# A change to a kernel

A Trainium2 kernel in raw Bass. Each change is traced through the code before it is run; then its result is given, and at the end why.

## The inputs

From the reference program:

~~~python
kernel_name = 'mk_prb_d4_jaxref_r8_1af2cd'
~~~

The reference program's inputs, by name, type and shape:

~~~text
L0_attn_x: float32 [8, 256, 128]
L0_attn_norm_w: float32 [128]
L0_attn_A_w: float32 [128, 128]
L0_attn_A_b: float32 [128]
L0_attn_B_w: float32 [128, 128]
L0_attn_C_w: float32 [128, 128]
L0_attn_D_w: float32 [128, 128]
L0_attn_out_w: float32 [128, 128]
L0_attn_out_b: float32 [128]
L0_ffn_gate_w: float32 [128, 8]
L0_ffn_Wg: float32 [8, 128, 352]
L0_ffn_Wu: float32 [8, 128, 352]
L0_ffn_Wd: float32 [8, 352, 128]
L0_ffn_Sg: float32 [128, 176]
L0_ffn_Su: float32 [128, 176]
L0_ffn_Sd: float32 [176, 128]
L1_attn_W_write: float32 [128, 128]
L1_attn_W_read: float32 [128, 128]
L1_attn_W_alpha: float32 [1, 128]
L1_attn_W_beta: float32 [1, 128]
L1_attn_A_log: float32 [1]
L1_attn_dt_bias: float32 [1]
L1_ffn_wqkv: float32 [2, 128, 1536]
L1_ffn_q_scale: float32 [2, 64]
L1_ffn_k_scale: float32 [2, 64]
L1_ffn_wo: float32 [2, 512, 128]
L1_ffn_ln_g: float32 [2, 128]
L1_ffn_ln_b: float32 [2, 128]
L1_ffn_w1: float32 [2, 128, 682]
L1_ffn_b1: float32 [2, 682]
L1_ffn_w2: float32 [2, 341, 128]
L1_ffn_b2: float32 [2, 128]
L2_attn_Wc_down: float32 [128, 64]
L2_attn_Wq_up: float32 [64, 128]
L2_attn_Wkv_up: float32 [64, 16]
L2_attn_Wc_proj: float32 [128, 128]
L2_ffn_Wqkv: float32 [6, 128, 3072]
L2_ffn_q_scale: float32 [6, 64]
L2_ffn_k_scale: float32 [6, 64]
L2_ffn_Wo: float32 [6, 1024, 128]
L2_ffn_ln_g: float32 [6, 128]
L2_ffn_ln_b: float32 [6, 128]
L2_ffn_W1: float32 [6, 128, 682]
L2_ffn_b1: float32 [6, 682]
L2_ffn_W2: float32 [6, 341, 128]
L2_ffn_b2: float32 [6, 128]
L3_attn_gamma: float32 [128]
L3_attn_beta: float32 [128]
L3_attn_Wq: float32 [128, 128]
L3_attn_Wk: float32 [128, 128]
L3_attn_Wv: float32 [128, 128]
L3_attn_Wr: float32 [128, 128]
L3_attn_u_bias: float32 [16, 8]
L3_attn_v_bias: float32 [16, 8]
L3_attn_Wo: float32 [128, 128]
L3_attn_bo: float32 [128]
L3_attn_rel_pos_emb: float32 [1251, 128]
L3_ffn_gate_w: float32 [128, 8]
L3_ffn_gate_up_w: float32 [8, 128, 512]
L3_ffn_down_w: float32 [8, 256, 128]
~~~

## The kernel

This version passes the check below. Parts that the changes do not touch are left out, as marked.

~~~python
from contextlib import ExitStack
import numpy as np
import concourse.bass as bass
from concourse import mybir
from concourse.alu_op_type import AluOpType as ALU
F32 = mybir.dt.float32
ACT = mybir.ActivationFunctionType
AX = mybir.AxisListType
P = 128
BATCH, LEN, DIM = 8, 256, 128
TOK = BATCH * LEN
BANK = 512
CH = TOK // BANK
TILES = TOK // P
# ... lines 15 to 18 left out
        self.nc, self.ctx, self.dram = nc, ctx, dram
        self.psum = ctx.enter_context(nc.psum_tensor("psum", [P, 8, BANK], F32))
# ... lines 21 to 26 left out
class Stage:
    count = 0
    def __init__(self, core):
        self.nc, self.core = core.nc, core
        self.ctx = ExitStack()
        self.sems = {}
        Stage.count += 1
        self.tag = f"s{Stage.count}"
    def __enter__(self):
        return self
    def __exit__(self, *args):
        self.ctx.close()
    def sb(self, name, shape):
        return self.ctx.enter_context(self.nc.sbuf_tensor(f"{self.tag}_{name}", shape, F32))
    def sem(self, name):
        if name not in self.sems:
            self.sems[name] = self.ctx.enter_context(self.nc.semaphore(f"{self.tag}_{name}"))
        return self.sems[name]
    def block(self):
        return self.nc.Block(no_gpsimd_drain=True)
    def clear(self):
        nums = sorted(s.num for s in self.sems.values())
        first = last = nums[0]
        for n in nums[1:] + [None]:
            if n != last + 1:
                self.nc.gpsimd.sem_clear(range(first, last + 1))
                first = n
            last = n
        self.nc.all_engine_barrier(sem_only=True)
def cols(i, width, size=None):
    return bass.ds(i * width, size or width)
def over(ap, *dims):
    return bass.AP(ap.tensor, ap.offset, [list(ap.ap[0])] + [list(d) for d in dims])
def load(core, names):
    nc, psum = core.nc, core.psum
    with Stage(core) as st:
        sem = st.sem
# ... lines 64 to 91 left out
                                 core.c["ident"][:, :]).then_inc(sem("turned"), 1)
# ... lines 93 to 99 left out
    nc, psum = core.nc, core.psum
    with Stage(core) as st:
        sem = st.sem
# ... lines 103 to 108 left out
                                 core.c["ident"][:, :]).then_inc(sem("turned"), 1)
# ... lines 110 to 120 left out
                    sp.dma_start(dst, rows[:, 4 * c:4 * c + 4, :]).then_inc(sem("stored"), 16)
                sp.wait_ge(sem("stored"), 16 * CH)
        st.clear()
def norm_programs(core, st, src, dst, eps, gain=None, bias=None, shift=False):
    nc, psum = core.nc, core.psum
    sem = st.sem
# ... lines 127 to 143 left out
                      start=True, stop=True).then_inc(sem("spread"), 1)
# ... lines 145 to 167 left out
                              ALU.subtract).then_inc(sem("centred"), 1)
        def norm(c):
            dve.wait_ge(sem("spread"), c + 1)
# ... lines 171 to 177 left out
            dve.wait_ge(sem("centred"), CH)
            dve.wait_ge(sem("std"), c + 1)
            dve.reciprocal(rstd[:, cols(c, 4)], rstd[:, cols(c, 4)]).then_inc(sem("inverse"), 1)
            dve.wait_ge(sem("inverse"), c + 1)
# ... lines 182 to 193 left out
            act.wait_ge(sem("centred"), c + 1)
# ... lines 195 to 203 left out
    def gpsimd(pool):
        pool.memset(ones[:, :], 1.0).then_inc(sem("ones"), 1)
    return tensor, vector, gpsimd, scalar, add_bias
def layernorm(core, src, dst, eps, gain=None, bias=None):
# ... lines 208 to 221 left out
    nc, psum = core.nc, core.psum
    with Stage(core) as st:
        sem = st.sem
        sq, diagonal, xr, part, residual = (
            st.sb(n, [P, CH, BANK]) for n in ("sq", "diagonal", "xr", "part", "residual"))
# ... lines 227 to 245 left out
                    act.wait_ge(sem("products"), 4 * g + 1)
# ... lines 247 to 249 left out
                    act.wait_ge(sem("products"), 4 * g + 3)
# ... lines 251 to 253 left out
                    act.wait_ge(sem("products"), 4 * g + 4)
# ... lines 255 to 269 left out
                              stop=True).then_inc(sem("spread"), 1)
                def project_out(g):
                    pe.wait_ge(sem("gated"), g + 1)
                    pe.matmul(psum[:, g, :], w[:, 4, :], h[:, g % 2, :], start=True, stop=True).then_inc(sem("out"), 1)
# ... lines 274 to 279 left out
                                  stop=True).then_inc(sem("products"), 1)
# ... lines 281 to 293 left out
                    dve.wait_ge(sem("spread"), g + 1)
# ... lines 295 to 298 left out
                    dve.wait_ge(sem("residual"), g + 1)
                    dve.scalar_tensor_tensor(core.x[:, cols(g, BANK)], psum[:, g, :], out_b, residual[:, g, :],
                                             ALU.add, ALU.add).then_inc(sem("done"), 1)
                for g in range(CH):
                    dve.tensor_tensor(residual[:, g, :], core.x[:, cols(g, BANK)], core.xn[:, cols(g, BANK)],
                                      ALU.add).then_inc(sem("residual"), 1)
                    dve.wait_ge(sem("d"), g + 1)
                    dve.wait_ge(sem("products"), 4 * g + 2)
# ... lines 307 to 322 left out
    nc, psum, dram = core.nc, core.psum, core.dram
# ... lines 324 to 326 left out
        sem = st.sem
# ... lines 328 to 331 left out
        top = st.sb("top", [P, TILES])
# ... lines 333 to 345 left out
                pe.wait_ge(sem("weights"), 1)
# ... lines 347 to 382 left out
                                  ALU.mult).then_inc(sem("weights"), 1)
# ... lines 384 to 392 left out
                sp.dma_start(core.comb_d, combT[:, :]).then_inc(sem("stored"), 16)
                sp.wait_ge(sem("stored"), 16)
        st.clear()
    with Stage(core) as st:
        sem = st.sem
# ... lines 398 to 423 left out
                        pe.wait_ge(sem("weighed"), units.index((j, buf, c)) + 1)
# ... lines 425 to 457 left out
                                      ALU.mult).then_inc(sem("weighed"), 1)
# ... lines 459 to 521 left out
def delta_rule(core):
    nc, psum = core.nc, core.psum
    C = 64
    NC = BANK // C
    NT = BANK // P
    with Stage(core) as st:
        sem = st.sem
        wide = lambda n: st.sb(n, [P, NT, P])
        flat = lambda t: t[:, :, :].rearrange("p t n -> p (t n)")
        bank = lambda i: psum[:, i, :].rearrange("p (t n) -> p t n", t=NT)
        sq, norm, rk, wk, beta, z, soft, cum, dec, tail = (
            wide(n) for n in ("sq", "norm", "rk", "wk", "beta", "z", "soft", "cum", "dec", "tail"))
        wks, wkd, wkt, rkd, xb, ncum = (wide(n) for n in ("wks", "wkd", "wkt", "rkd", "xb", "ncum"))
        LT, T, N, TD, ND, TO, NO, intraT = (wide(n) for n in ("LT", "T", "N", "TD", "ND", "TO", "NO", "intraT"))
        T2, N2, T4, N4, N8, X1, X2, X3, X4 = (wide(n) for n in ("T2", "N2", "T4", "N4", "N8", "X1", "X2", "X3", "X4"))
        Q, QT, Z1, Z2, PP, R = (wide(n) for n in ("Q", "QT", "Z1", "Z2", "PP", "R"))
        wkd_t, wkt_t, vsc, U, WT, vn, oT = (wide(n) for n in ("wkd_t", "wkt_t", "vsc", "U", "WT", "vn", "oT"))
        S = st.sb("S", [P, 2, P])
# ... lines 540 to 572 left out
                    act.activation(flat(N), psum[:, 6, :], ACT.Copy).then_inc(sem("N"), 1)
# ... lines 574 to 617 left out
                    pe.wait_ge(sem("N"), 1)
# ... lines 619 to 675 left out
                    pe.wait_ge(sem("oT"), 1)
# ... lines 677 to 689 left out
                    dve.reciprocal(flat(norm), flat(norm)).then_inc(sem("inverse"), 1)
                    dve.wait_ge(sem("inverse"), 1)
# ... lines 692 to 695 left out
                    dve.memset(wk2[:, :, 0:1], 0.0).then_inc(sem("wk"), 1)
                    dve.tensor_copy(wk2[:, :, 1:LEN], rk2[:, :, 0:LEN - 1]).then_inc(sem("wk"), 1)
# ... lines 698 to 708 left out
                    dve.wait_ge(sem("wk"), 2)
# ... lines 710 to 731 left out
                    dve.wait_ge(sem("N"), 1)
# ... lines 733 to 776 left out
                                    psum[:, 4:6, 0:LEN]).then_inc(sem("oT"), 1)
                    dve.tensor_tensor(flat(z), core.x[:, cols(g, BANK)], x_g, ALU.add).then_inc(sem("residual"), 1)
                    dve.wait_ge(sem("residual"), 1)
                    dve.wait_ge(sem("projected"), 1)
                    dve.tensor_tensor(core.x[:, cols(g, BANK)], psum[:, 0, :], flat(z), ALU.add).then_inc(sem("done"), 1)
            st.clear()
def mlp(core, w, prefetch):
    psum = core.psum
    with Stage(core) as st:
        sem = st.sem
# ... lines 787 to 829 left out
                                   bias=w["cols"][:, nic + ic:nic + ic + 1]).then_inc(sem("gelu"), 1)
                    if ic == 0 and c + 1 < CH:
                        add_bias(act, c + 1)
            def residual(dve, c):
                dve.wait_ge(sem("down"), (c + 1) * nic)
                y = core.y[:, cols(c, BANK)]
                dve.scalar_tensor_tensor(y, psum[:, 4 + c, :], w["cols"][:, 2 * nic:2 * nic + 1], y,
                                         ALU.add, ALU.add).then_inc(sem("out"), 1)
# ... lines 838 to 845 left out
                    dve.scalar_tensor_tensor(hid[:, k % 2, :], psum[:, 2 + k % 2, :], w["cols"][:, ic:ic + 1],
                                             gel[:, k % 2, :], ALU.add, ALU.mult).then_inc(sem("hidden"), 1)
# ... lines 848 to 851 left out
def local_attention(core, st, heads, window, wqkv, wo, tab, mask):
    nc, psum = core.nc, core.psum
    DH, W, KW = 64, window, 2 * window
    G = heads // 8
# ... lines 856 to 860 left out
    sem = st.sem
    units = [(b, g, t) for b in range(BATCH) for g in range(G) for t in range(2)]
    N = len(units)
    PER = 2 * G
    Q, K, V, TURN, SCORES, OUT = 0, 1, 2, 3, 4, 6
    FLIPS = 1 if narrow else 2
    BF16, I32 = mybir.dt.bfloat16, mybir.dt.int32
    MAGIC, NEWTON = 0x5F3759DF, 14
# ... lines 869 to 881 left out
    mx = st.sb("mx", [P, 2, 8])
    sp = st.sb("sp", [P, 2, 8 * KW])
    prT = st.sb("prT", [P, 2, FLIPS * BANK])
    inv = st.sb("inv", [P, 2, 8])
    o = st.sb("o", [P, 2, BANK])
    oT = st.sb("oT", [P, 2, 4, LEN])
# ... lines 888 to 890 left out
    square_sum, product = (st.sb(n, [P, 32])[:, :] for n in ("square_sum", "product"))
    TL, XL, OL = 3, 5, 6
# ... lines 893 to 901 left out
    def tensor(pe):
        ident = core.c["ident"]
        def bank_free(kind, u):
            i = turns.index((kind, u))
            if i:
                pe.wait_ge(*evicted(*turns[i - 1]))
# ... lines 908 to 923 left out
        def turn_probs(u, i):
            pe.wait_ge(sem("centred"), u + 1)
            bank_free(("probs", "probs2")[i], u)
            for j in range(4):
                mm = pe.transpose(psum[:, TURN, cols(j, P)], sp[:, u % 2, cols(4 * i + j, P)], ident[:, :])
            mm.then_inc(sem("probs_turned"), 1)
# ... lines 930 to 936 left out
        def scores(u):
# ... lines 938 to 948 left out
        def weigh(u):
# ... lines 950 to 955 left out
            for j in range(4):
                for w in range(NW):
                    for e in range(2):
                        src = va if w % 2 == 1 else vb
                        at = (2 * j + e) * (DH + 1)
                        rows, key = slice(0, P), (2 * j + e) * P
                        if narrow:
                            at = ((w // 2) * 4 + j) * (DH + 1)
                            rows, key = slice(DH * e, DH * e + DH), j * P
# ... lines 965 to 969 left out
        def turn_out(u):
            pe.wait_ge(sem("o"), u + 1)
            bank_free("out", u)
            for j in range(4):
                mm = pe.transpose(psum[:, TURN, cols(j, P)], o[:, u % 2, cols(j, P)], ident[:, :])
            mm.then_inc(sem("o_turned"), 1)
        def project_out(j):
            g = units[2 * j][1]
            pe.wait_ge(sem("oT"), 2 * j + 2)
            for i in range(4):
                mm = pe.matmul(psum[:, V, 0:LEN], wo[:, 4 * g + i, :], oT[:, j % 2, i, :],
                               start=(i == 0), stop=(i == 3))
            mm.then_inc(sem("out"), 1)
        for s in range(N + OL):
            new, turned, old, done = s < N, 0 <= s - TL < N, 0 <= s - XL < N, 0 <= s - OL < N
# ... lines 985 to 1032 left out
    def sync(sp_):
        for u, (b, g, t) in enumerate(units):
            r = u % RING
            done = sem(f"vb{r}")
# ... lines 1037 to 1054 left out
    def scalar(act):
# ... lines 1056 to 1060 left out
        def exps(u, i):
            act.wait_ge(sem("probs_turned"), FLIPS * u + i + 1)
            if u >= 2:
                act.wait_ge(sem("weighed"), u - 1)
            act.activation(prT[:, u % 2, cols(i, BANK)], psum[:, TURN, :], ACT.Exp,
                           scale=8.0).then_inc(sem("probs"), 1)
# ... lines 1067 to 1079 left out
        def keep_v(u):
# ... lines 1081 to 1088 left out
            for c in range(2):
                for e in range(2):
                    last = act.activation(
# ... lines 1092 to 1102 left out
        def shift(b):
# ... lines 1104 to 1106 left out
            act.activation(hT[half:, b % 2, 1:LEN], core.y[half:, bass.ds(b * LEN, LEN - 1)],
                           ACT.Copy).then_inc(sem("shifted"), 1)
# ... lines 1109 to 1126 left out
    def gpsimd(pool):
        pool.memset(kT[:, :, :, 0:W], 0.0).then_inc(sem("k_pad"), 1)
        pool.memset(va[:, :, :].rearrange("p r (h d) -> p r h d", d=DH + 1)[:, :, :, DH:], 1.0).then_inc(sem("v_ones"), 1)
        def add(u, kind, name):
            pool.wait_ge(sem(("q_rotated", "k_rotated")[kind]), u + 1)
            pool.tensor_tensor(cs[:, kind, u % 3, :], cs[:, kind, u % 3, :], sn[:, kind, u % 2, :],
                               ALU.add).then_inc(sem(name), 1)
        def newton(j):
# ... lines 1135 to 1139 left out
            pool.tensor_scalar(y.bitcast(I32), square_sum.bitcast(I32), -0.5, float(MAGIC), ALU.mult,
                               ALU.add).then_inc(sem("step"), 1)
            for i in range(3):
                at = NEWTON * j + 2 + 4 * i
                pool.wait_ge(sem("step"), at)
                pool.tensor_tensor(product, y, y, ALU.mult).then_inc(sem("step"), 1)
                pool.wait_ge(sem("step"), at + 1)
                pool.tensor_tensor(product, product, square_sum, ALU.mult).then_inc(sem("step"), 1)
                pool.wait_ge(sem("step"), at + 2)
                pool.tensor_scalar(product, product, -0.5, 1.5, ALU.mult, ALU.add).then_inc(sem("step"), 1)
                pool.wait_ge(sem("step"), at + 3)
                pool.tensor_tensor(y, y, product, ALU.mult).then_inc(sem("step"), 1)
# ... lines 1152 to 1171 left out
    def vector(dve):
# ... lines 1173 to 1175 left out
        dve.tensor_copy(ident16[:, :], core.c["ident"][:, :]).then_inc(sem("band"), 1)
        for w in range(NW):
            rows = slice(W * w, W * w + W)
            for t in range(2):
                dve.tensor_copy(band[rows, t, :], mask[rows, W * w:W * w + KW]).then_inc(sem("band"), 1)
        dve.wait_ge(sem("band"), 1 + 2 * NW)
        dve.memset(band[0:W, 0, 0:W], NEG).then_inc(sem("band"), 1)
        zeros = [(slice(DH * e, DH * e + W), VW // 2) for e in range(2)] if narrow else [(slice(0, half), VW)]
        for rows, width in zeros:
            last = dve.memset(vb[rows, :, 0:width].rearrange("p (r t) n -> p r t n", t=2)[:, :, 0, :], 0.0)
        last.then_inc(sem("v_zeros"), 1)
        def rotate(u, kind, part):
            bank = (Q, K)[kind]
            t, hd = units[u][2], DH // 2
            x = psum[:, bank, :].rearrange("p (h d) -> p h d", h=8)
            if part == 0:
                dve.wait_ge(sem(("q_squared", "k_squared")[kind]), u + 1)
                if u >= 3:
                    dve.wait_ge(sem(("q_unit", "k_unit")[kind]), u - 2)
                if u >= 2:
                    dve.wait_ge(sem(("q_sum", "k_sum")[kind]), u - 1)
                dve.tensor_tensor(cs[:, kind, u % 3, :].rearrange("p (h d) -> p h d", h=8), x,
                                  over(tab[:, t, 2 * kind, :], [0, 8], [1, DH]), ALU.mult)
                return
            y = sn[:, kind, u % 2, :].rearrange("p (h d) -> p h d", h=8)
            swapped = bass.AP(x.tensor, x.offset + hd, [list(x.ap[0]), [DH, 8], [-hd, 2], [1, hd]])
            dve.tensor_tensor(y.rearrange("p h (f d) -> p h f d", f=2), swapped,
                              over(tab[:, t, 2 * kind + 1, :], [0, 8], [hd, 2], [1, hd]),
                              ALU.mult).then_inc(sem(("q_rotated", "k_rotated")[kind]), 1)
        def norms(u, kind):
            dve.tensor_reduce(ss[:, (u // 2) % 2, u % 2, 8 * kind:8 * kind + 8], sq[:, kind, :].rearrange("p (h d) -> p h d", h=8),
                              AX.X, ALU.add).then_inc(sem(("q_summed", "k_summed")[kind]), 1)
        def bank_scores():
            return psum[:, SCORES:SCORES + 2, 0:4 * KW].rearrange("p e (j k) -> p j e k", j=4)
        def top(u):
            dve.wait_ge(sem("scores"), u + 1)
            dve.tensor_reduce(mx[:, u % 2, :].rearrange("p (j e) -> p j e", e=2), bank_scores(),
                              AX.X, ALU.max).then_inc(sem("max"), 1)
        def centre(u):
            dve.wait_ge(sem("max"), u + 1)
            if u >= 2:
                dve.wait_ge(sem("probs_turned"), FLIPS * (u - 1))
            dve.tensor_tensor(sp[:, u % 2, :].rearrange("p (j e k) -> p j e k", j=4, e=2), bank_scores(),
                              over(mx[:, u % 2, :], [2, 4], [1, 2], [0, KW]), ALU.subtract).then_inc(sem("centred"), 1)
        def bank_out():
            return psum[:, OUT:OUT + 2, 0:4 * (DH + 1)].rearrange("p e (j d) -> p e j d", d=DH + 1)
        def inverse(u):
            dve.wait_ge(sem("weighed"), u + 1)
            dve.reciprocal(inv[:, u % 2, :].rearrange("p (e j d) -> p e j d", e=2, d=1),
                           bank_out()[:, :, :, DH:]).then_inc(sem("inverse"), 1)
        def normal(u):
            dve.wait_ge(sem("inverse"), u + 1)
            if u >= 2:
                dve.wait_ge(sem("o_turned"), u - 1)
            dve.tensor_tensor(o[:, u % 2, :].rearrange("p (j e d) -> p e j d", j=4, e=2), bank_out()[:, :, :, 0:DH],
                              over(inv[:, u % 2, :], [4, 2], [1, 4], [0, DH]), ALU.mult).then_inc(sem("o"), 1)
        def add(j):
            y = core.y[:, cols(units[2 * j][0], LEN)]
            dve.wait_ge(sem("out"), j + 1)
            if j >= 1:
                dve.wait_ge(sem("added"), j)
            dve.tensor_tensor(y, y, psum[:, V, 0:LEN], ALU.add).then_inc(sem("added"), 1)
        for s in range(N + OL + 1):
            if s > OL and (s - OL - 1) % 2 == 1:
                add((s - OL - 1) // 2)
            if 0 <= s - OL < N:
                inverse(s - OL)
            if 0 <= s - TL - 1 < N:
                top(s - TL - 1)
                centre(s - TL - 1)
            if 0 <= s - OL < N:
                normal(s - OL)
            if s < N:
                rotate(s, 0, 0)
                rotate(s, 0, 1)
                norms(s, 0)
                rotate(s, 1, 0)
                rotate(s, 1, 1)
                norms(s, 1)
    with st.block() as block:
        block.tensor(tensor)
        block.vector(vector)
        block.gpsimd(gpsimd)
# ... lines 1259 to 1265 stand in the diff
    src = core.xn if causal else core.h
    SCORES, SIDE, TURN, WEIGHED, BACK = 0, 2, 4, 6, 7
    AHEAD, RAW, REL, W3 = 6, 3, 8, 384
    BF16 = mybir.dt.bfloat16
    units = []
    for b in range(BATCH):
        for t in range(2):
            for rows in range(2):
                if causal and t == 0:
                    units.append((b, t, rows, (0, 1, 2, 3), P))
                else:
                    units += [(b, t, rows, (2 * i, 2 * i + 1), LEN) for i in range(2)]
    N, PER = len(units), len(units) // BATCH
    last_of = {(b, t): max(n for n, u in enumerate(units) if u[:2] == (b, t)) for b in range(BATCH) for t in range(2)}
    FIRST = -4 if causal else -AHEAD - 1
    XL, WL = 2, 3
    side = {n: [] for n in range(FIRST, N + 8)}
    if not causal:
        for u in range(N):
            side[u - AHEAD] += [("r", u, i) for i in range(4)]
    for b in range(BATCH):
        if causal:
            side[b * PER - 4] += [("lat", b, 0)]
            side[b * PER - 3] += [("q", b, 0), ("q", b, 1)]
            side[b * PER - 2] += [("k", b, 0), ("v", b, 0)]
        else:
            side[b * PER - AHEAD - 1] += [("q", b, 0), ("q", b, 1)]
            side[b * PER - 3] += [("k", b, 0), ("k", b, 1)]
            side[b * PER - 2] += [("v", b, 0)]
        for t in range(2):
            side[last_of[b, t] + WL + 2] += [("turn", b, t)]
        side[last_of[b, 1] + WL + 3] += [("out", b, 0)]
    order = [task for n in range(FIRST, N + 8) for task in side[n]]
    def side_bank(task):
        return SIDE + order.index(task) % 2
    with Stage(core) as st:
        sem = st.sem
        def freed(task):
            kind, i, j = task
            if kind == "r":
                return (sem("raw_act"), 3 * i + j + 1) if j < 3 else (sem("raw_dve"), i + 1)
            if kind == "q" or kind == "k" and not causal:
                return sem(kind + "_kept"), 2 * i + j + 1
            if kind == "turn":
                return sem("oT"), 2 * i + j + 1
            return sem({"lat": "lat", "k": "k_kept", "v": "v_kept", "out": "done"}[kind]), i + 1
        qu = st.sb("qu", [P, 2, 4, LEN])
        kS = st.sb("kS", [P, 2, 1 if causal else 4, LEN])
        vp = st.sb("vp", [P, 2, 2, 1 if causal else H, ROW])
        sp = st.sb("sp", [P, 3, 2, BANK])
        prT = st.sb("prT", [P, 2, 8, P])
        mx = st.sb("mx", [P, 3, 8])
        oA = st.sb("oA", [P, 2, BANK])
        inv = st.sb("inv", [P, 2, H])
        o = st.sb("o", [P, 2, P])
        oT = st.sb("oT", [P, 2, LEN])
        KD = P // 2 if causal else P
        wq = st.sb("wq", [KD, H, ROW])
        wk = st.sb("wk", [KD, 4 if causal else H, ROW])
        if causal:
            w = core.c["l2_w"]
            lat = st.sb("lat", [KD, 2, LEN])
            ident16 = st.ctx.enter_context(nc.sbuf_tensor(st.tag + "_ident16", [P, P], BF16))
            band = st.ctx.enter_context(nc.sbuf_tensor(st.tag + "_band", [P, P], BF16))
        else:
            w = core.c["l3_w"]
            wr = st.sb("wr", [P, H, ROW])
            rS = st.sb("rS", [P, 4, BANK])
            qv = st.sb("qv", [P, 2, 4, LEN])
            bias = st.sb("bias", [P, 4, 2])
            raw = st.sb("raw", [P, RAW, 4, W3])
            rel = st.sb("rel", [P, REL, 2, BANK])
        def heads_of(n):
            return units[n][3]
        def tensor(pe):
            ident = core.c["ident"]
            def bank_free(task):
                at = order.index(task)
                if at >= 2:
                    pe.wait_ge(*freed(order[at - 2]))
            def wide_weights(wide, i):
                return wide[:, 4 * i:4 * i + 4, :].rearrange("p h c -> p (h c)")
# ... lines 1348 to 1351 left out
            def query(b, i):
                bank_free(("q", b, i))
                if causal:
                    pe.wait_ge(sem("lat"), b + 1)
                rhs = lat[:, b % 2, :] if causal else src[:, cols(b, LEN)]
                for j in range(2):
                    mm = pe.matmul(psum[:, side_bank(("q", b, i)), cols(j, LEN)], wide_weights(wq, 2 * i + j), rhs,
                                   start=True, stop=True)
                mm.then_inc(sem("q_in"), 1)
            def key(b, i):
                bank_free(("k", b, i))
                rhs = lat[:, b % 2, :] if causal else src[:, cols(b, LEN)]
                for j in range(1 if causal else 2):
                    mm = pe.matmul(psum[:, side_bank(("k", b, i)), cols(j, LEN)], wide_weights(wk, 2 * i + j), rhs,
                                   start=True, stop=True)
                mm.then_inc(sem("k_in"), 1)
            def value(b):
# ... lines 1369 to 1376 left out
                mm.then_inc(sem("v_in"), 1)
            def relative(u, j):
                b, t, rows, hqs, keys = units[u]
                bank_free(("r", u, j))
                if j == 0:
                    pe.wait_ge(sem("q_kept"), 2 * b + 2)
                c, e = divmod(j, 2)
                r = slice(ROW * (2 * rows + e), ROW * (2 * rows + e) + ROW)
                pe.matmul(psum[:, side_bank(("r", u, j)), 0:W3], qv[r, b % 2, hqs[c], cols(t, P)],
                          rS[r, hqs[c], P - P * t:P - P * t + W3], start=True, stop=True).then_inc(sem("product"), 1)
            def open_scores(n):
                b, t, rows, hqs, keys = units[n]
                if n >= 1:
                    pe.wait_ge(sem("centred" if causal else "added"), n)
                if n == last_of.get((b - 1, 1), -1) + 1:
                    pe.wait_ge(sem("q_kept"), 2 * b + 2)
                    pe.wait_ge(sem("k_kept"), b + 1 if causal else 2 * b + 2)
# ... lines 1394 to 1398 left out
            def score(n, c, e):
                b, t, rows, hqs, keys = units[n]
                r = slice(ROW * (2 * rows + e), ROW * (2 * rows + e) + ROW)
                return pe.matmul(psum[:, SCORES + e, cols(c, keys)], qu[r, b % 2, hqs[c], cols(t, P)],
                                 kS[r, b % 2, 0 if causal else hqs[c], 0:keys], start=not causal, stop=True,
                                 skip_group_check=True)
            def turn_probs(n, i):
                pe.wait_ge(sem("centred"), n + 1)
                if n >= 1:
                    pe.wait_ge(sem("probs"), 2 * n - 1 + i)
                for j in range(4):
                    mm = pe.transpose(psum[:, TURN + i, cols(j, P)], sp[:, n % 3, i, cols(j, P)], ident[:, :])
                mm.then_inc(sem("probs_turned"), 1)
            def weigh(n):
                b, t, rows, hqs, keys = units[n]
                pe.wait_ge(sem("probs"), 2 * n + 2)
                if n == last_of[b, t] + 1 - sum(1 for u in units if u[:2] == (b, t)):
                    pe.wait_ge(sem("v_kept"), b + 1)
# ... lines 1417 to 1419 left out
                for c in range(4):
                    i, s = divmod(c, blocks)
                    for e in range(2):
                        r = ROW * (2 * rows + e)
                        head = 0 if causal else 4 * hqs[i] + 2 * rows + e
                        mm = pe.matmul(psum[r:r + ROW, WEIGHED, cols(hqs[i], P)], vp[:, b % 2, s, head, :],
                                       prT[:, n % 2, 4 * e + c, :], start=(s == 0), stop=(s == blocks - 1),
                                       skip_group_check=True)
                mm.then_inc(sem("weighed"), 1)
            def turn_back(b, t):
                pe.wait_ge(sem("oA"), 2 * b + t + 1)
                if 2 * b + t >= 1:
                    pe.wait_ge(sem("o"), 2 * b + t)
                for j in range(4):
                    mm = pe.transpose(psum[:, BACK, cols(j, P)], oA[:, t, cols(j, P)], ident[:, :])
                mm.then_inc(sem("back"), 1)
            def turn_out(b, t):
                bank_free(("turn", b, t))
                pe.wait_ge(sem("o"), 2 * b + t + 1)
                pe.transpose(psum[:, side_bank(("turn", b, t)), 0:P], o[:, t, :], ident[:, :]).then_inc(sem("o_turned"), 1)
            def project_out(b):
                bank_free(("out", b, 0))
                pe.wait_ge(sem("oT"), 2 * b + 2)
                proj = core.c["l2_proj"][:, :] if causal else w[:, 4, :]
                pe.matmul(psum[:, side_bank(("out", b, 0)), 0:LEN], proj, oT[:, b % 2, :], start=True,
                          stop=True).then_inc(sem("out"), 1)
# ... lines 1446 to 1450 left out
            for n in range(FIRST, N + 8):
                u = n + AHEAD
                s_on, r_on = 0 <= n < N, not causal and 0 <= u < N
# ... lines 1454 to 1494 left out
        def sync(sp_):
# ... lines 1496 to 1498 left out
            spread = core.dram["l3_cols"].rearrange("(q r d) c -> r d q c", q=4, r=4)
            for r in range(4):
                sp_.dma_start(bias[ROW * r:ROW * r + DH, :, :], spread[r, :, :, 0:2]).then_inc(sem("bias"), 16)
            def row(u):
                b, t = units[u][:2]
                return core.rel_d[2 * b + t:2 * b + t + 1, :], u % 4
            def store(u):
                row_u, k = row(u)
                sp_.wait_ge(sem("raw_act"), 3 * u + 3)
                sp_.wait_ge(sem("raw_dve"), u + 1)
                dst = row_u.rearrange("a (p n) -> (a p) n", p=P)
                sp_.dma_start(dst[:, 4 * k * W3:4 * (k + 1) * W3],
                              raw[:, u % RAW, :, :].rearrange("p h n -> p (h n)")).then_inc(sem(f"stored{u % RAW}"), 16)
            def fetch(u):
                row_u, k = row(u)
# ... lines 1514 to 1516 left out
                skew = row_u[:, P - 1:P - 1 + P * (core.rel_pitch - 1)].rearrange("a (p n) -> (a p) n", p=P)
# ... lines 1518 to 1525 left out
        def keep_raw(engine, u, j):
            engine.wait_ge(sem("product"), 4 * u + j + 1)
            if u >= RAW:
                engine.wait_ge(sem(f"stored{u % RAW}"), 16 * (u // RAW))
            c, e = divmod(j, 2)
            return raw[:, u % RAW, 2 * e + c, :], psum[:, side_bank(("r", u, j)), 0:W3]
        def scalar(act):
            def exps(n, i):
                act.wait_ge(sem("probs_turned"), 2 * n + i + 1)
                if n >= 2:
                    act.wait_ge(sem("weighed"), n - 1)
                act.activation(prT[:, n % 2, 4 * i:4 * i + 4, :], psum[:, TURN + i, :].rearrange("p (j n) -> p j n", j=4),
                               ACT.Exp, scale=scale).then_inc(sem("probs"), 1)
            def relative(u, j):
                dst, at = keep_raw(act, u, j)
                act.activation(dst, at, ACT.Copy).then_inc(sem("raw_act"), 1)
            for n in range(FIRST, N + 8):
                u = n + AHEAD
                r_on = not causal and 0 <= u < N
# ... lines 1545 to 1560 left out
                for task in side[n]:
                    kind, b, j = task
                    at = psum[:, side_bank(task), :]
# ... lines 1564 to 1574 left out
                    elif kind == "k":
# ... lines 1576 to 1578 left out
                        dst = kS[:, b % 2, 0:1, :] if causal else kS[:, b % 2, 2 * j:2 * j + 2, :]
                        act.activation(dst, at[:, 0:LEN * (1 if causal else 2)].rearrange("p (h n) -> p h n", n=LEN),
                                       ACT.Copy).then_inc(sem("k_kept"), 1)
                    elif kind == "v":
# ... lines 1583 to 1587 left out
                        v_at = at[:, 0:LEN].rearrange("p (s h d) -> p s h d", s=2, d=DH)
# ... lines 1589 to 1666 left out
            def residual(b):
                x = core.x[:, cols(b, LEN)]
                bo = core.c["small"][:, 3:4] if causal else core.c["l3_cols"][:, 2:3]
                dve.wait_ge(sem("out"), b + 1)
                dve.scalar_tensor_tensor(x, psum[:, side_bank(("out", b, 0)), 0:LEN], bo, x, ALU.add,
                                         ALU.add).then_inc(sem("done"), 1)
# ... lines 1673 to 1881 left out
~~~

## The check

Each version is built for the chip and then run in the instruction-level simulator with its race detector on. The run must end, and the outputs must be finite and agree with the reference within bounds. A version can fail by a data race, a semaphore race, a deadlock, NaN or inf, wrong values, a read of memory that it has not written, or a refusal by the build. The simulator fills memory that was never written with NaN and refuses most reads of bytes that still belong to an earlier tile.

## Change 1, to the kernel above

~~~diff
--- before.py
+++ after.py
@@ -1259,7 +1259,370 @@
         block.scalar(scalar)
         block.sync(sync)
     st.clear()
+def relative_attention(core):
+    nc, psum = core.nc, core.psum
+    H, DH, ROW = 16, 8, 32
+    scale = 1.0 / float(np.sqrt(DH))
+    src = core.h
+    SCORES, SIDE, TURN, WEIGHED, BACK = 0, 2, 4, 6, 7
+    AHEAD, RAW, REL, W3 = 6, 3, 8, 384
+    units = [(b, t, hq) for b in range(BATCH) for t in range(2) for hq in range(4)]
+    N, PER = len(units), len(units) // BATCH
+    last_of = {(b, t): PER * b + 4 * t + 3 for b in range(BATCH) for t in range(2)}
+    FIRST = -AHEAD - 1
+    XL, WL = 2, 3
+    RAW_ORDER = (2, 3, 0, 1)
+    side = {n: [] for n in range(FIRST, N + 8)}
+    for u in range(N):
+        side[u - AHEAD] += [("r", u, i) for i in range(4)]
+    for b in range(BATCH):
+        side[b * PER - AHEAD - 1] += [("q", b, 0), ("q", b, 1)]
+        side[b * PER - 3] += [("k", b, 0), ("k", b, 1)]
+        side[b * PER - 2] += [("v", b, 0)]
+        for t in range(2):
+            side[last_of[b, t] + WL + 2] += [("turn", b, t)]
+        side[last_of[b, 1] + WL + 3] += [("out", b, 0)]
+    order = [task for n in range(FIRST, N + 8) for task in side[n]]
+    def side_bank(task):
+        return SIDE + order.index(task) % 2
+    with Stage(core) as st:
+        sem = st.sem
+        def freed(task):
+            kind, i, j = task
+            if kind == "r":
+                return (sem("raw_dve"), i + 1) if j == 1 else (sem("raw_act"), 3 * i + (1, 0, 2, 3)[j])
+            if kind == "turn":
+                return sem("oT"), 2 * i + j + 1
+            if kind == "v" or kind == "out":
+                return sem({"v": "v_kept", "out": "done"}[kind]), i + 1
+            return sem(kind + "_kept"), 2 * i + j + 1
+        qu = st.sb("qu", [P, 2, 4, LEN])
+        kS = st.sb("kS", [P, 2, 4, LEN])
+        vp = st.sb("vp", [P, 2, 2, H, ROW])
+        sp = st.sb("sp", [P, 3, 2, BANK])
+        prT = st.sb("prT", [P, 2, 8, P])
+        mx = st.sb("mx", [P, 3, 8])
+        oA = st.sb("oA", [P, 2, BANK])
+        inv = st.sb("inv", [P, 2, H])
+        o = st.sb("o", [P, 2, P])
+        oT = st.sb("oT", [P, 2, LEN])
+        wq = st.sb("wq", [P, H, ROW])
+        wk = st.sb("wk", [P, H, ROW])
+        w = core.c["l3_w"]
+        wr = st.sb("wr", [P, H, ROW])
+        rS = st.sb("rS", [P, 4, BANK])
+        qv = st.sb("qv", [P, 2, 4, LEN])
+        bias = st.sb("bias", [P, 4, 2])
+        raw = st.sb("raw", [P, RAW, 4, W3])
+        rel = st.sb("rel", [P, REL, 2, BANK])
+        def tensor(pe):
+            ident = core.c["ident"]
+            def bank_free(task):
+                at = order.index(task)
+                if at >= 2:
+                    pe.wait_ge(*freed(order[at - 2]))
+            def wide_weights(wide, i):
+                return wide[:, 4 * i:4 * i + 4, :].rearrange("p h c -> p (h c)")
+            def query(b, i):
+                bank_free(("q", b, i))
+                for j in range(2):
+                    mm = pe.matmul(psum[:, side_bank(("q", b, i)), cols(j, LEN)], wide_weights(wq, 2 * i + j),
+                                   src[:, cols(b, LEN)], start=True, stop=True)
+                mm.then_inc(sem("q_in"), 1)
+            def key(b, i):
+                bank_free(("k", b, i))
+                for j in range(2):
+                    mm = pe.matmul(psum[:, side_bank(("k", b, i)), cols(j, LEN)], wide_weights(wk, 2 * i + j),
+                                   src[:, cols(b, LEN)], start=True, stop=True)
+                mm.then_inc(sem("k_in"), 1)
+            def value(b):
+                bank_free(("v", b, 0))
+                for s in range(2):
+                    mm = pe.matmul(psum[:, side_bank(("v", b, 0)), cols(s, P)],
+                                   src[:, bass.ds(b * LEN + s * P, P)], w[:, 2, :], start=True, stop=True)
+                mm.then_inc(sem("v_in"), 1)
+            def relative(u, j):
+                b, t, hq = units[u]
+                bank_free(("r", u, j))
+                if j == 0:
+                    pe.wait_ge(sem("q_kept"), 2 * b + 2)
+                row = ROW * RAW_ORDER[j]
+                pe.matmul(psum[:, side_bank(("r", u, j)), 0:W3], qv[row:row + ROW, b % 2, hq, cols(t, P)],
+                          rS[row:row + ROW, hq, P - P * t:P - P * t + W3], start=True,
+                          stop=True).then_inc(sem("product"), 1)
+            def scores_free(n, c):
+                b = units[n][0]
+                if n >= 1:
+                    pe.wait_ge(sem("added"), 2 * (n - 1) + c + 1)
+                if c == 1:
+                    pe.wait_ge(sem("scores"), 2 * n + 1)
+                if n % PER == 0 and c == 0:
+                    pe.wait_ge(sem("q_kept"), 2 * b + 2)
+                    pe.wait_ge(sem("k_kept"), 2 * b + 2)
+            def score(n, c, e):
+                b, t, hq = units[n]
+                row = ROW * (2 * c + e)
+                return pe.matmul(psum[:, SCORES + e, cols(c, LEN)], qu[row:row + ROW, b % 2, hq, cols(t, P)],
+                                 kS[row:row + ROW, b % 2, hq, :], start=True, stop=True, skip_group_check=True)
+            def products(n, u, c):
+                s_on, r_on = 0 <= n < N, 0 <= u < N
+                if s_on:
+                    scores_free(n, c)
+                for e in range(2):
+                    if s_on:
+                        mm = score(n, c, e)
+                    if r_on:
+                        relative(u, 2 * c + e)
+                if s_on:
+                    mm.then_inc(sem("scores"), 1)
+            def turn_probs(n, i):
+                pe.wait_ge(sem("centred"), n + 1)
+                if n >= 1:
+                    pe.wait_ge(sem("probs"), 2 * n - 1 + i)
+                for j in range(4):
+                    mm = pe.transpose(psum[:, TURN + i, cols(j, P)], sp[:, n % 3, i, cols(j, P)], ident[:, :])
+                mm.then_inc(sem("probs_turned"), 1)
+            def weigh(n):
+                b, t, hq = units[n]
+                pe.wait_ge(sem("probs"), 2 * n + 2)
+                if n % 4 == 0:
+                    pe.wait_ge(sem("v_kept"), b + 1)
+                    if 2 * b + t >= 1:
+                        pe.wait_ge(sem("oA"), 2 * b + t)
+                for s in range(2):
+                    for r in range(4):
+                        c, e = divmod(r, 2)
+                        mm = pe.matmul(psum[ROW * r:ROW * r + ROW, WEIGHED, cols(hq, P)], vp[:, b % 2, s, 4 * hq + r, :],
+                                       prT[:, n % 2, 4 * e + 2 * c + s, :], start=(s == 0), stop=(s == 1),
+                                       skip_group_check=True)
+                mm.then_inc(sem("weighed"), 1)
+            def turn_back(b, t):
+                pe.wait_ge(sem("oA"), 2 * b + t + 1)
+                if 2 * b + t >= 1:
+                    pe.wait_ge(sem("o"), 2 * b + t)
+                for j in range(4):
+                    mm = pe.transpose(psum[:, BACK, cols(j, P)], oA[:, t, cols(j, P)], ident[:, :])
+                mm.then_inc(sem("back"), 1)
+            def turn_out(b, t):
+                bank_free(("turn", b, t))
+                pe.wait_ge(sem("o"), 2 * b + t + 1)
+                pe.transpose(psum[:, side_bank(("turn", b, t)), 0:P], o[:, t, :], ident[:, :]).then_inc(sem("o_turned"), 1)
+            def project_out(b):
+                bank_free(("out", b, 0))
+                pe.wait_ge(sem("oT"), 2 * b + 2)
+                pe.matmul(psum[:, side_bank(("out", b, 0)), 0:LEN], w[:, 4, :], oT[:, b % 2, :], start=True,
+                          stop=True).then_inc(sem("out"), 1)
+            pe.wait_ge(sem("weights"), 1)
+            for i in range(4):
+                pe.matmul(psum[:, 4 + i, :], wide_weights(wr, i), core.c["l3_remb"][:, :], start=True,
+                          stop=True).then_inc(sem("r_in"), 1)
+            for n in range(FIRST, N + 8):
+                u = n + AHEAD
+                if u == 0:
+                    pe.wait_ge(sem("rS"), 4)
+                products(n, u, 0)
+                if 0 <= n - XL < N:
+                    turn_probs(n - XL, 0)
+                products(n, u, 1)
+                if 0 <= n - XL < N:
+                    turn_probs(n - XL, 1)
+                if 0 <= n - WL < N:
+                    weigh(n - WL)
+                for b in range(BATCH):
+                    for t in range(2):
+                        if n == last_of[b, t] + WL + 1:
+                            turn_back(b, t)
+                for kind, i, j in side[n]:
+                    if kind == "q":
+                        query(i, j)
+                    elif kind == "k":
+                        key(i, j)
+                    elif kind == "v":
+                        value(i)
+                    elif kind == "turn":
+                        turn_out(i, j)
+                    elif kind == "out":
+                        project_out(i)
+        def sync(sp_):
+            sp_.wait_ge(sem("bias_zero"), 1)
+            spread = core.dram["l3_cols"].rearrange("(q r d) c -> r d q c", q=4, r=4)
+            for r in range(4):
+                sp_.dma_start(bias[ROW * r:ROW * r + DH, :, :], spread[r, :, :, 0:2]).then_inc(sem("bias"), 16)
+            def row(u):
+                b, t = units[u][:2]
+                return core.rel_d[2 * b + t:2 * b + t + 1, :], u % 4
+            def store(u):
+                row_u, k = row(u)
+                sp_.wait_ge(sem("raw_act"), 3 * u + 3)
+                sp_.wait_ge(sem("raw_dve"), u + 1)
+                dst = row_u.rearrange("a (p n) -> (a p) n", p=P)
+                sp_.dma_start(dst[:, 4 * k * W3:4 * (k + 1) * W3],
+                              raw[:, u % RAW, :, :].rearrange("p h n -> p (h n)")).then_inc(sem(f"stored{u % RAW}"), 16)
+            def fetch(u):
+                row_u, k = row(u)
+                sp_.wait_ge(sem(f"stored{u % RAW}"), 16 * (u // RAW + 1))
+                if u >= REL:
+                    sp_.wait_ge(sem("added"), 2 * (u - REL + 1))
+                skew = row_u[:, P - 1:P - 1 + P * (core.rel_pitch - 1)].rearrange("a (p n) -> (a p) n", p=P)
+                sp_.dma_start(rel[:, u % REL, :, :].rearrange("p e (c n) -> p (e c) n", c=2),
+                              skew[:, 4 * k * W3:4 * (k + 1) * W3].rearrange("p (h n) -> p h n", h=4)[:, :, 0:LEN]
+                              ).then_inc(sem(f"rel{u % REL}"), 16)
+            for u in range(N + 1):
+                if u < N:
+                    store(u)
+                if u >= 1:
+                    fetch(u - 1)
+        def keep_raw(engine, u, j):
+            engine.wait_ge(sem("product"), 4 * u + j + 1)
+            if u >= RAW:
+                engine.wait_ge(sem(f"stored{u % RAW}"), 16 * (u // RAW))
+            c, e = divmod(RAW_ORDER[j], 2)
+            return raw[:, u % RAW, 2 * e + c, :], psum[:, side_bank(("r", u, j)), 0:W3]
+        def scalar(act):
+            def exps(n, i):
+                act.wait_ge(sem("probs_turned"), 2 * n + i + 1)
+                if n >= 2:
+                    act.wait_ge(sem("weighed"), n - 1)
+                act.activation(prT[:, n % 2, 4 * i:4 * i + 4, :], psum[:, TURN + i, :].rearrange("p (j n) -> p j n", j=4),
+                               ACT.Exp, scale=scale).then_inc(sem("probs"), 1)
+            def relative(u, j):
+                dst, at = keep_raw(act, u, j)
+                act.activation(dst, at, ACT.Copy).then_inc(sem("raw_act"), 1)
+            for n in range(FIRST, N + 8):
+                u = n + AHEAD
+                r_on = 0 <= u < N
+                if r_on:
+                    relative(u, 0)
+                if 0 <= n - XL < N:
+                    exps(n - XL, 0)
+                if r_on:
+                    relative(u, 2)
+                    relative(u, 3)
+                if 0 <= n - XL < N:
+                    exps(n - XL, 1)
+                for b in range(BATCH):
+                    for t in range(2):
+                        if n == last_of[b, t] + WL:
+                            act.wait_ge(sem("weighed"), last_of[b, t] + 1)
+                            if b >= 1:
+                                act.wait_ge(sem("back"), 2 * b + t - 1)
+                            act.activation(oA[:, t, :], psum[:, WEIGHED, :], ACT.Copy).then_inc(sem("oA"), 1)
+                for task in side[n]:
+                    kind, b, j = task
+                    at = psum[:, side_bank(task), :]
+                    if kind == "k":
+                        act.wait_ge(sem("k_in"), 2 * b + j + 1)
+                        if b >= 2:
+                            act.wait_ge(sem("scores"), 2 * PER * (b - 1))
+                        act.activation(kS[:, b % 2, 2 * j:2 * j + 2, :], at.rearrange("p (h n) -> p h n", n=LEN),
+                                       ACT.Copy).then_inc(sem("k_kept"), 1)
+                    elif kind == "v":
+                        act.wait_ge(sem("v_in"), b + 1)
+                        if b == 0:
+                            act.wait_ge(sem("v_ones"), 1)
+                        if b >= 2:
+                            act.wait_ge(sem("weighed"), PER * (b - 1))
+                        v_at = at[:, 0:LEN].rearrange("p (s h d) -> p s h d", s=2, d=DH)
+                        act.activation(vp[:, b % 2, :, :, 0:DH], v_at,
+                                       ACT.Copy).then_inc(sem("v_kept"), 1)
+                    elif kind == "turn":
+                        act.wait_ge(sem("o_turned"), 2 * b + j + 1)
+                        if b >= 2:
+                            act.wait_ge(sem("out"), b - 1)
+                        act.activation(oT[:, b % 2, cols(j, P)], at[:, 0:P], ACT.Copy).then_inc(sem("oT"), 1)
+        def gpsimd(pool):
+            pool.memset(vp[:, :, :, :, :], 0.0).then_inc(sem("v_zero"), 1)
+            pool.wait_ge(sem("v_zero"), 1)
+            pool.memset(vp[:, :, :, :, DH:DH + 1], 1.0).then_inc(sem("v_ones"), 1)
+            for n in range(N):
+                pool.wait_ge(sem("max"), n + 1)
+                at = sp[:, n % 3, :, :].rearrange("p e (c k) -> p (e c) k", c=2)
+                pool.tensor_tensor(at, at, over(mx[:, n % 3, 0:4], [1, 4], [0, LEN]), ALU.subtract
+                                   ).then_inc(sem("centred"), 1)
+        def vector(dve):
+            dve.memset(bias[:, :, :], 0.0).then_inc(sem("bias_zero"), 1)
+            for wide in (wq, wk, wr):
+                last = dve.memset(wide[:, :, :], 0.0)
+            last.then_inc(sem("w_zero"), 1)
+            dve.wait_ge(sem("w_zero"), 1)
+            for wide, i in ((wq, 0), (wk, 1), (wr, 3)):
+                last = dve.tensor_copy(wide[:, :, 0:DH], w[:, i, :].rearrange("p (h d) -> p h d", d=DH))
+            last.then_inc(sem("weights"), 1)
+            for i in range(4):
+                dve.wait_ge(sem("r_in"), i + 1)
+                dve.tensor_copy(rS[:, i, :], psum[:, 4 + i, :]).then_inc(sem("rS"), 1)
+            def query(b, j):
+                at = psum[:, side_bank(("q", b, j)), :].rearrange("p (h n) -> p h n", h=2)
+                dve.wait_ge(sem("q_in"), 2 * b + j + 1)
+                if b == 0:
+                    dve.wait_ge(sem("bias"), 64)
+                if b >= 2:
+                    dve.wait_ge(sem("scores"), 2 * PER * (b - 1))
+                dve.tensor_tensor(qv[:, b % 2, 2 * j:2 * j + 2, :], at,
+                                  over(bias[:, 2 * j:, 1:], [2, 2], [0, LEN]), ALU.add)
+                dve.tensor_tensor(qu[:, b % 2, 2 * j:2 * j + 2, :], at,
+                                  over(bias[:, 2 * j:, 0:], [2, 2], [0, LEN]), ALU.add).then_inc(sem("q_kept"), 1)
+            def add_relative(n, c):
+                dve.wait_ge(sem("scores"), 2 * n + c + 1)
+                if c == 0:
+                    dve.wait_ge(sem(f"rel{n % REL}"), 16 * (n // REL + 1))
+                    if n >= 3:
+                        dve.wait_ge(sem("probs_turned"), 2 * (n - 2))
+                dve.tensor_tensor(sp[:, n % 3, :, cols(c, LEN)], psum[:, SCORES:SCORES + 2, cols(c, LEN)],
+                                  rel[:, n % REL, :, cols(c, LEN)], ALU.add).then_inc(sem("added"), 1)
+            def top(n):
+                dve.wait_ge(sem("added"), 2 * n + 2)
+                dve.tensor_reduce(mx[:, n % 3, 0:4], sp[:, n % 3, :, :].rearrange("p e (c k) -> p (e c) k", c=2),
+                                  AX.X, ALU.max).then_inc(sem("max"), 1)
+            def normal(b, t):
+                back = psum[:, BACK, :].rearrange("p (h c) -> p h c", c=ROW)
+                dve.wait_ge(sem("back"), 2 * b + t + 1)
+                dve.reciprocal(inv[:, t, :].rearrange("p (h c) -> p h c", c=1), back[:, :, DH:DH + 1]).then_inc(sem("inverse"), 1)
+                dve.wait_ge(sem("inverse"), 2 * b + t + 1)
+                if b >= 1:
+                    dve.wait_ge(sem("o_turned"), 2 * b + t - 1)
+                dve.tensor_tensor(o[:, t, :].rearrange("p (h d) -> p h d", d=DH), back[:, :, 0:DH],
+                                  over(inv[:, t, :], [1, H], [0, DH]), ALU.mult).then_inc(sem("o"), 1)
+            def residual(b):
+                x = core.x[:, cols(b, LEN)]
+                bo = core.c["l3_cols"][:, 2:3]
+                dve.wait_ge(sem("out"), b + 1)
+                dve.scalar_tensor_tensor(x, psum[:, side_bank(("out", b, 0)), 0:LEN], bo, x, ALU.add,
+                                         ALU.add).then_inc(sem("done"), 1)
+            for n in range(FIRST, N + 8):
+                u = n + AHEAD
+                for kind, b, j in side[n - 1] if n > FIRST else []:
+                    if kind == "out":
+                        residual(b)
+                if 0 <= n < N:
+                    add_relative(n, 0)
+                if 0 <= u < N:
+                    dst, at = keep_raw(dve, u, 1)
+                    dve.tensor_copy(dst, at).then_inc(sem("raw_dve"), 1)
+                if 0 <= n < N:
+                    add_relative(n, 1)
+                for b in range(BATCH):
+                    for t in range(2):
+                        if n == last_of[b, t] + WL + 1:
+                            normal(b, t)
+                if 0 <= n < N:
+                    top(n)
+                for kind, b, j in side[n]:
+                    if kind == "q":
+                        query(b, j)
+            for kind, b, j in side[N + 7]:
+                if kind == "out":
+                    residual(b)
+        with st.block() as block:
+            block.tensor(tensor)
+            block.vector(vector)
+            block.gpsimd(gpsimd)
+            block.scalar(scalar)
+            block.sync(sync)
+        st.clear()
 def wide_attention(core, causal):
+    if not causal:
+        return relative_attention(core)
     nc, psum = core.nc, core.psum
     H, DH, ROW = 16, 8, 32
     scale = 1.0 / float(np.sqrt(DH))
~~~

### Trace

1. Inventory, in diff order.
   - `relative_attention` is new; `wide_attention(core, False)` returns it.
   - Units become `(b, t, hq)`: N = 64, PER = 8, FIRST = -7.
   - `RAW_ORDER = (2, 3, 0, 1)` permutes the row groups of the relative products. `freed` maps side banks 2 and 3 to `raw_act`, `raw_dve` and the `_kept` semaphores.
   - SBUF tiles keep the names and sizes of the old non-causal branch.
   - PE: `products(n, u, c)` interleaves `score` (banks 0, 1) with `relative` (banks 2, 3). `scores` and `added` now count two per unit.
   - SP: store and fetch through `core.rel_d`. ACT: `relative` 0, 2, 3, exps, oA, k, v, oT. Pool: memsets of `vp` and the subtraction of the max. DVE: weights, rS, `add_relative`, top, normal, residual.

2. Is the side-bank map consistent with the eviction order? ACT runs `relative(u, 0)`, then 2, then 3, so its increments for unit u are 3u+1, 3u+2 and 3u+3. `(1, 0, 2, 3)[j]` gives 1, 2, 3 for j = 0, 2, 3, and j = 1 goes to `raw_dve` u+1. For u = 0, j = 2, PE waits for the task two places earlier, r0, through `raw_act` 1. `order` puts the four r tasks ahead of q, k and v in each list, as PE issues them. This closes.

3. Does the row permutation misplace data? j = 0 uses rows 64..95 of `qv` and `rS`. `keep_raw` computes `divmod(2, 2)` = (1, 0), so slot 2e+c = 1. The score with c = 1, e = 0 uses row 64 and lands in bank 0, columns 256..511. `sp` seen as `p (e c) n` has that block at 1 as well. The heads match. In `weigh`, r = 2c+e, and `prT` slot 4e+2c+s matches the transpose of `sp[.., e, cols(2c+s)]`.

4. The DRAM path. Partition p of the skewed view starts at p·pitch + 127 - p, and 256 elements end at most at 382, inside one W3 = 384 block. `fetch(u)` therefore needs only `store(u)`, and it waits for `stored{u % RAW}` at 16·(u//3+1): u = 0 gives 16, u = 32 gives 176, u = 63 gives 352. Ring slot `rel[u % 8]` for u = 8 waits for `added` ≥ 2, both halves of unit 0. Each ring slot has its own DMA semaphore, as the Trainium skill's DMA page asks. No stale read appears.

5. SBUF rings. `add_relative(3, 0)` waits for `probs_turned` 2, both turns of unit 0, before it writes `sp` slot 0. `mx` slot 0 is rewritten only after that, and `centred` 1 precedes those turns. `prT` waits for `weighed` n-1. For b = 2, q waits for `scores` 16, all eight units of batch 0; its `qv` products were issued before those last scores. The bias tile is zeroed, then DMA-filled, and `bias` 64 is awaited. `vp` is zeroed, then gets ones, and `v_ones` is awaited. These writers precede their readers.

6. Can progress stop? In a middle trip, n = 20, u = 26: PE score half 0 needs `added` 39. DVE then adds half 0 and evicts product 1, while ACT evicts product 0. PE turns unit 18, whose `centred` came from `top(18)`, and half 1 needs `added` 40. DVE reaches that from `add_relative(19, 1)` in its previous trip. Raw slot 2 needs `store(23)`, and SP ahead of it needs only `added` through unit 14. At the end, `out` of batch 7 is in side[69] and its residual runs at trip 70. No cycle appears.

7. Who may touch score banks 0 and 1 together? PE for unit n, half 1 waits for
   `pe.wait_ge(sem("added"), 2 * (n - 1) + c + 1)` and `pe.wait_ge(sem("scores"), 2 * n + 1)`.
   The second is PE's own first half finishing; neither names the DVE read of that half. DVE for half 0 waits for `scores` ≥ 2n+1 and reads `psum[:, SCORES:SCORES + 2, cols(0, LEN)]`. For n = 20 both sides open at `scores` = 41: DVE reads columns 0..255 of banks 0 and 1, all quadrants, and PE writes columns 256..511 of the same banks and quadrants. Does anything between them order the pair? `turn_probs(18, 0)` waits for `centred` 19 and `probs` 36, both older than `added` 41. The interleaved products wait for `raw_act` and for side tasks. `relative(26, 2)` waits for `raw_act`, and `relative(26, 3)` for `raw_dve` 27, which follows `added` 41 on DVE. However, `score(20, 1, 0)` and `score(20, 1, 1)` are both issued before `relative(26, 3)`. That wait comes too late to help.

8. The other boundary: `score(21, 0, e)` waits for `added` ≥ 41, the half-0 addition of unit 20. `add_relative(20, 1)` reads columns 256..511 of both banks and raises `added` to 42. Could `relative(26, 3)` order it? Its `raw_dve` increment comes before that addition on DVE, so it does not. PE can again write bank 0 or 1 while DVE reads it. The column ranges are disjoint, so no byte is overwritten early, but the Trainium skill's PSUM page says that disjoint columns of one bank and quadrant still collide and that the hardware does not arbitrate.

9. Does the first unit already show it? For n = 0, half 1 has no `added` wait at all, only `scores` 1. `add_relative(0, 0)` starts at `scores` 1 once `rel0` has arrived, which was requested six trips before. `score(0, 1, 0)` therefore has no ordering against that read. The removed form, `pe.wait_ge(sem("centred" if causal else "added"), n)`, counted whole units; the halved counts guard columns, not banks.

10. Weighing. Layout, DMA, rings and progress close. The fault met first is the unordered pair on banks 0 and 1, PE write against DVE read, present from unit 0 and repeated at both halves of each unit. Its values would be right under byte-level tracking, so the remaining doubt is whether the detector works per bank; the stated check counts a bank conflict as a race. The forecast is a PSUM bank conflict.

Verdict before the run: it fails with a data race (chance of passing: 23 in 100).

### Result

The version failed with a data race.

~~~text
PsumBankConflict: PSUM bank conflict (core 0): DVE READ(psum) and the earlier PE WRITE(psum) both use PSUM bank 0, partitions 0-31, and nothing orders them: the earlier instruction is PE instruction #21415 and engine DVE is only synchronized with PE instructions through #21413.
Prior Instruction I-14607 :  PE Matmult wait:S[s18_scores]>=1 out=[dt.float32@psum_set+256:[[4096, 128], [1, 256]]] in=[dt.float32@s18_kS_set+131072:[[2048, 32], [1, 256]], dt.float32@s18_qu_set+131072:[[2048, 32], [1, 128]]] start_tensor_calc=True stop_tensor_calc=True tile_size=(32, 128) tile_position=(64, 0) 
Current Instruction I-17269 : DVE TensorTensor wait:S[s18_rel0]>=16 out=[dt.float32@s18_sp_set:[[3072, 128], [512, 2], [1, 256]]] in=[dt.float32@psum_set:[[4096, 128], [512, 2], [1, 256]], dt.float32@s18_rel_set:[[8192, 128], [512, 2], [1, 256]]] op=AluOpType.add  update:S[s18_added]++1
~~~

## Trying a fix

Step 9 found it, and steps 7 and 8 its repeats: PE #21415, `score(0, 1, 0)` at `psum` +256, `scores` ≥ 1, against the DVE `TensorTensor` of half 0 in bank 0. Each PE half must wait for the preceding half's addition, at both boundaries.

~~~diff
--- before.py
+++ after.py
@@ -1353,6 +1353,6 @@
             def scores_free(n, c):
                 b = units[n][0]
-                if n >= 1:
-                    pe.wait_ge(sem("added"), 2 * (n - 1) + c + 1)
+                if n + c >= 1:
+                    pe.wait_ge(sem("added"), 2 * n + c)
                 if c == 1:
                     pe.wait_ge(sem("scores"), 2 * n + 1)
~~~

PE half c now waits for `added` 2n + c, so every earlier DVE read of banks 0 and 1 has ended. The new risk is a cycle: half 1 needs `add_relative(n, 0)`, which stands before DVE's copy of product 1 and needs only half 0, `rel` and older turns. Half 0 needs the previous DVE trip. Neither closes a cycle. A later fault hidden so far is the larger doubt. Chance of passing: 86 in 100.

The patched version passed the check.

The run confirms the cause and that no new cycle or hidden fault shows in the simulator; the patched version was not run on a chip. The patch cures the fault. It gives up the overlap of one half's matmuls with the other half's addition, keeping the halved counts. PE's `scores` self-wait is now redundant. "needs only half 0, `rel` and older turns" omits DVE's queue order: the previous trip's `query` and a `residual` also come first.

## Why change 1 failed

The deciding rule is the message's: same bank and partitions, with nothing ordering the pair. The Trainium skill's PSUM page agrees that disjoint columns collide. Where the accesses overlap on a chip, the outcome is `PSUM_COLLISION` and wrong data in the read. Before the change, `open_scores` waited for `added` ≥ n before unit n, which likely protected the banks by whole unit; its DVE reader is left out.

The trace in hindsight. Step 9 decided it and names exactly the reported pair; step 7 gives the mechanism.

False details:
- Step 6, "only `added` through unit 14": before `store(23)` SP runs `fetch(21)`, which needs `added` 28, units 0 to 13.
- Step 7, "`probs` 36": `turn_probs(18, 0)` waits for 2·18-1+0 = 35.
- Step 9, "requested six trips before": SP issues `fetch(0)` after `store(1)`, whose products come in trip -5.
- Step 9, "The removed form": the diff removes no line; `open_scores` stays in `wide_attention`, and only the non-causal call no longer reaches it.
- Step 10, "at both halves of each unit": no score write follows unit 63's half-1 read.
- Step 10, "the stated check counts a bank conflict as a race": the check lists a data race and does not mention bank conflicts. Only the result shows that one is counted so.

The result settles step 10's doubt: for this pair of engines in PSUM the detector goes by the shared bank and partitions, not by shared bytes. The failing run stopped before the later-unit races of steps 7 and 8; the patched version's wait for `2 * n + c` orders those pairs too, and its run passed.

To carry over. When a whole-unit PSUM handshake is split into halves, check that each half's write and the other half's read use different banks or different quadrants, or are ordered, directly or through other waits, because counts that protect disjoint columns do not protect a shared bank and quadrant.
